# Earlier layernorm statistics in the second layer's expert blocks, and constant loads issued from the sync queue

A Trainium2 kernel in raw Bass, reviewed for correctness before it was run.

## The reference

~~~python
import numpy as np
import jax
import jax.numpy as jnp
def _softmax(x, axis=-1):
    return jax.nn.softmax(x, axis=axis)
def _gelu(x):
    return jax.nn.gelu(x, approximate=True)
def _silu(x):
    return jax.nn.silu(x)
def _sigmoid(x):
    return jax.nn.sigmoid(x)
def _layernorm(x, axis=-1, eps=1e-05):
    m = jnp.mean(x, axis=axis, keepdims=True)
    v = jnp.var(x, axis=axis, keepdims=True)
    return (x - m) / jnp.sqrt(v + eps)
def _scatter_add(tgt, idx, src, axis=0):
    return tgt.at[idx].add(src)
def _segment_sum(src, seg, n):
    return jax.ops.segment_sum(src, seg, n)
kernel_name = 'mk_macaron_d2_jaxref_r8_421d48'
def setup_inputs(seed: int=0):
    np.random.seed(seed)
    _w = jnp.asarray
    def _L0_attn_setup():
        import jax, jax.numpy as jnp
        import numpy as np
        HID = 256
        HEADS = 16
        HD = HID // HEADS
        EPS = 1e-06
        def _heads(x, b, s):
            return x.reshape(b, s, HEADS, HD).transpose(0, 2, 1, 3)
        key = jax.random.key(seed)
        ks = jax.random.split(key, 9)
        s = 1.0 / np.sqrt(HID)
        return {'hidden_states': jax.random.normal(ks[0], (4, 512, HID), jnp.float32), 'q_w': jax.random.normal(ks[1], (HID, HID), jnp.float32) * s, 'q_b': jnp.zeros((HID,), jnp.float32), 'k_w': jax.random.normal(ks[2], (HID, HID), jnp.float32) * s, 'k_b': jnp.zeros((HID,), jnp.float32), 'v_w': jax.random.normal(ks[3], (HID, HID), jnp.float32) * s, 'v_b': jnp.zeros((HID,), jnp.float32), 'o_w': jax.random.normal(ks[4], (HID, HID), jnp.float32) * s, 'o_b': jnp.zeros((HID,), jnp.float32)}
    _L0_attn_in = _L0_attn_setup()
    def _L0_ffn_setup():
        import jax, jax.numpy as jnp
        import numpy as np
        TOP_K = 4
        key = jax.random.key(seed)
        ks = jax.random.split(key, 5)
        H, I, E = (256, 96, 32)
        s = 0.02
        return {'hidden_states': jax.random.normal(ks[0], (1, 128, H), jnp.float32), 'router_w': jax.random.normal(ks[1], (E, H), jnp.float32) * s, 'gate_w': jax.random.normal(ks[2], (E, I, H), jnp.float32) * s, 'up_w': jax.random.normal(ks[3], (E, I, H), jnp.float32) * s, 'down_w': jax.random.normal(ks[4], (E, H, I), jnp.float32) * s}
    _L0_ffn_in = _L0_ffn_setup()
    def _L1_attn_setup():
        import jax, jax.numpy as jnp
        import numpy as np
        T, B, H, N2 = (512, 2, 256, 8)
        def _s4d_kernel(log_dt, A_real_log, A_imag, C_re, C_im, L):
            dt = jnp.exp(log_dt)[:, None]
            A = -jnp.exp(A_real_log) + 1j * A_imag
            dtA = A * dt
            C = (C_re + 1j * C_im) * (jnp.exp(dtA) - 1.0) / A
            vander = jnp.exp(dtA[:, :, None] * jnp.arange(L))
            return 2.0 * jnp.einsum('hn,hnl->hl', C, vander).real
        key = jax.random.key(seed)
        k1, k2, k3, k4, k5 = jax.random.split(key, 5)
        x = jax.random.normal(k1, (T, B, H), dtype=jnp.float32)
        D_param = jax.random.normal(k2, (H,), dtype=jnp.float32)
        u = jax.random.uniform(k3, (H,), dtype=jnp.float32)
        log_dt = u * (jnp.log(0.1) - jnp.log(0.001)) + jnp.log(0.001)
        A_real_log = jnp.full((H, N2), jnp.log(0.5), dtype=jnp.float32)
        A_imag = jnp.broadcast_to(np.pi * jnp.arange(N2, dtype=jnp.float32), (H, N2))
        C_re = jax.random.normal(k4, (H, N2), dtype=jnp.float32)
        C_im = jax.random.normal(k5, (H, N2), dtype=jnp.float32)
        return {'x': x, 'D_param': D_param, 'log_dt': log_dt, 'A_real_log': A_real_log, 'A_imag': A_imag, 'C_re': C_re, 'C_im': C_im}
    _L1_attn_in = _L1_attn_setup()
    def _L1_ffn_setup():
        import jax, jax.numpy as jnp
        import numpy as np
        HIDDEN = 256
        N_EXPERTS = 8
        N_SHARED = 2
        TOP_K = 2
        MOE_FF = 176
        SHARED_FF = N_SHARED * MOE_FF
        SCALE = 2.5
        BATCH, SEQ = (2, 128)
        key = jax.random.key(seed)
        ks = jax.random.split(key, 8)
        s = 0.02
        return {'hidden_states': jax.random.normal(ks[0], (BATCH, SEQ, HIDDEN), jnp.float32), 'gate_w': jax.random.normal(ks[1], (N_EXPERTS, HIDDEN), jnp.float32) * s, 'shared_wg': jax.random.normal(ks[2], (SHARED_FF, HIDDEN), jnp.float32) * s, 'shared_wu': jax.random.normal(ks[3], (SHARED_FF, HIDDEN), jnp.float32) * s, 'shared_wd': jax.random.normal(ks[4], (HIDDEN, SHARED_FF), jnp.float32) * s, 'exp_wg': jax.random.normal(ks[5], (N_EXPERTS, MOE_FF, HIDDEN), jnp.float32) * s, 'exp_wu': jax.random.normal(ks[6], (N_EXPERTS, MOE_FF, HIDDEN), jnp.float32) * s, 'exp_wd': jax.random.normal(ks[7], (N_EXPERTS, HIDDEN, MOE_FF), jnp.float32) * s}
    _L1_ffn_in = _L1_ffn_setup()
    _d = {'L0_attn_hidden_states': _L0_attn_in['hidden_states'], 'L0_attn_q_w': _L0_attn_in['q_w'], 'L0_attn_q_b': _L0_attn_in['q_b'], 'L0_attn_k_w': _L0_attn_in['k_w'], 'L0_attn_k_b': _L0_attn_in['k_b'], 'L0_attn_v_w': _L0_attn_in['v_w'], 'L0_attn_v_b': _L0_attn_in['v_b'], 'L0_attn_o_w': _L0_attn_in['o_w'], 'L0_attn_o_b': _L0_attn_in['o_b'], 'L0_ffn_router_w': _L0_ffn_in['router_w'], 'L0_ffn_gate_w': _L0_ffn_in['gate_w'], 'L0_ffn_up_w': _L0_ffn_in['up_w'], 'L0_ffn_down_w': _L0_ffn_in['down_w'], 'L1_attn_D_param': _L1_attn_in['D_param'], 'L1_attn_log_dt': _L1_attn_in['log_dt'], 'L1_attn_A_real_log': _L1_attn_in['A_real_log'], 'L1_attn_A_imag': _L1_attn_in['A_imag'], 'L1_attn_C_re': _L1_attn_in['C_re'], 'L1_attn_C_im': _L1_attn_in['C_im'], 'L1_ffn_gate_w': _L1_ffn_in['gate_w'], 'L1_ffn_shared_wg': _L1_ffn_in['shared_wg'], 'L1_ffn_shared_wu': _L1_ffn_in['shared_wu'], 'L1_ffn_shared_wd': _L1_ffn_in['shared_wd'], 'L1_ffn_exp_wg': _L1_ffn_in['exp_wg'], 'L1_ffn_exp_wu': _L1_ffn_in['exp_wu'], 'L1_ffn_exp_wd': _L1_ffn_in['exp_wd']}
    _x0 = _d['L0_attn_hidden_states']
    _d['L0_attn_hidden_states'] = jax.random.normal(jax.random.fold_in(jax.random.key(seed), 1), (4, 512, 256), dtype=_x0.dtype)
    del _x0
    return _d
def reference(L0_attn_hidden_states, L0_attn_q_w, L0_attn_q_b, L0_attn_k_w, L0_attn_k_b, L0_attn_v_w, L0_attn_v_b, L0_attn_o_w, L0_attn_o_b, L0_ffn_router_w, L0_ffn_gate_w, L0_ffn_up_w, L0_ffn_down_w, L1_attn_D_param, L1_attn_log_dt, L1_attn_A_real_log, L1_attn_A_imag, L1_attn_C_re, L1_attn_C_im, L1_ffn_gate_w, L1_ffn_shared_wg, L1_ffn_shared_wu, L1_ffn_shared_wd, L1_ffn_exp_wg, L1_ffn_exp_wu, L1_ffn_exp_wd):
    def _L0_attn_ref(hidden_states, q_w, q_b, k_w, k_b, v_w, v_b, o_w, o_b):
        import jax, jax.numpy as jnp
        import numpy as np
        HID = 256
        HEADS = 16
        HD = HID // HEADS
        EPS = 1e-06
        def _heads(x, b, s):
            return x.reshape(b, s, HEADS, HD).transpose(0, 2, 1, 3)
        b, s, _ = hidden_states.shape
        q = _heads(hidden_states @ q_w.T + q_b, b, s)
        k = _heads(hidden_states @ k_w.T + k_b, b, s)
        v = _heads(hidden_states @ v_w.T + v_b, b, s)
        qp = jax.nn.elu(q) + 1.0
        kp = jax.nn.elu(k) + 1.0
        kv = jnp.einsum('bhsd,bhse->bhde', kp, v)
        z = jnp.einsum('bhsd,bhd->bhs', qp, kp.sum(axis=2))[..., None]
        attn = jnp.einsum('bhsd,bhde->bhse', qp, kv) / (z + EPS)
        out = attn.transpose(0, 2, 1, 3).reshape(b, s, HID)
        return out @ o_w.T + o_b
    def _L0_ffn_ref(hidden_states, router_w, gate_w, up_w, down_w):
        import jax, jax.numpy as jnp
        import numpy as np
        TOP_K = 4
        B, S, H = hidden_states.shape
        E = router_w.shape[0]
        x = hidden_states.reshape(-1, H)
        logits = x @ router_w.T
        probs = jax.nn.softmax(logits.astype(jnp.float32), axis=-1)
        rw, sel = jax.lax.top_k(probs, TOP_K)
        rw = rw / jnp.sum(rw, axis=-1, keepdims=True)
        rw = rw.astype(x.dtype)
        def body(acc, expert):
            gw, uw, dw, e = expert
            w_tok = jnp.sum(jnp.where(sel == e, rw, 0.0), axis=-1)
            h = jax.nn.silu(x @ gw.T) * (x @ uw.T)
            y = h @ dw.T
            return (acc + w_tok[:, None] * y, None)
        acc0 = jnp.zeros_like(x)
        out, _ = jax.lax.scan(body, acc0, (gate_w, up_w, down_w, jnp.arange(E)))
        return out.reshape(B, S, H)
    def _L1_attn_ref(x, D_param, log_dt, A_real_log, A_imag, C_re, C_im):
        import jax, jax.numpy as jnp
        import numpy as np
        T, B, H, N2 = (512, 2, 256, 8)
        def _s4d_kernel(log_dt, A_real_log, A_imag, C_re, C_im, L):
            dt = jnp.exp(log_dt)[:, None]
            A = -jnp.exp(A_real_log) + 1j * A_imag
            dtA = A * dt
            C = (C_re + 1j * C_im) * (jnp.exp(dtA) - 1.0) / A
            vander = jnp.exp(dtA[:, :, None] * jnp.arange(L))
            return 2.0 * jnp.einsum('hn,hnl->hl', C, vander).real
        seq_len = x.shape[0]
        residual = x * D_param
        xb = jnp.transpose(x, (1, 2, 0))
        k = _s4d_kernel(log_dt, A_real_log, A_imag, C_re, C_im, seq_len)
        n = 2 * seq_len
        k_f = jnp.fft.rfft(k, n=n)
        x_f = jnp.fft.rfft(xb, n=n)
        out = jnp.fft.irfft(x_f * k_f, n=n)[..., :seq_len]
        return jnp.transpose(out, (2, 0, 1)) + residual
    def _L1_ffn_ref(hidden_states, gate_w, shared_wg, shared_wu, shared_wd, exp_wg, exp_wu, exp_wd):
        import jax, jax.numpy as jnp
        import numpy as np
        HIDDEN = 256
        N_EXPERTS = 8
        N_SHARED = 2
        TOP_K = 2
        MOE_FF = 176
        SHARED_FF = N_SHARED * MOE_FF
        SCALE = 2.5
        BATCH, SEQ = (2, 128)
        B, S, D = hidden_states.shape
        T = B * S
        xf = hidden_states.reshape(T, D)
        scores = jax.nn.sigmoid(xf @ gate_w.T)
        topk_w, topk_idx = jax.lax.top_k(scores, TOP_K)
        topk_w = topk_w / (topk_w.sum(axis=-1, keepdims=True) + 1e-20)
        topk_w = topk_w * SCALE
        shared_out = jax.nn.silu(xf @ shared_wg.T) * (xf @ shared_wu.T) @ shared_wd.T
        h = jax.nn.silu(jnp.einsum('td,efd->etf', xf, exp_wg)) * jnp.einsum('td,efd->etf', xf, exp_wu)
        all_out = jnp.einsum('etf,edf->etd', h, exp_wd)
        picked = all_out[topk_idx, jnp.arange(T)[:, None]]
        routed_out = (topk_w[..., None] * picked).sum(axis=1)
        return (shared_out + routed_out).reshape(B, S, D)
    x = L0_attn_hidden_states
    x = x + 0.5 * _L0_ffn_ref(_layernorm(x, axis=-1), L0_ffn_router_w, L0_ffn_gate_w, L0_ffn_up_w, L0_ffn_down_w)
    x = x + _L0_attn_ref(_layernorm(x, axis=-1), L0_attn_q_w, L0_attn_q_b, L0_attn_k_w, L0_attn_k_b, L0_attn_v_w, L0_attn_v_b, L0_attn_o_w, L0_attn_o_b)
    x = x + 0.5 * _L0_ffn_ref(_layernorm(x, axis=-1), L0_ffn_router_w, L0_ffn_gate_w, L0_ffn_up_w, L0_ffn_down_w)
    x = x + 0.5 * _L1_ffn_ref(_layernorm(x, axis=-1), L1_ffn_gate_w, L1_ffn_shared_wg, L1_ffn_shared_wu, L1_ffn_shared_wd, L1_ffn_exp_wg, L1_ffn_exp_wu, L1_ffn_exp_wd)
    x = x + _L1_attn_ref(_layernorm(x, axis=-1), L1_attn_D_param, L1_attn_log_dt, L1_attn_A_real_log, L1_attn_A_imag, L1_attn_C_re, L1_attn_C_im)
    x = x + 0.5 * _L1_ffn_ref(_layernorm(x, axis=-1), L1_ffn_gate_w, L1_ffn_shared_wg, L1_ffn_shared_wu, L1_ffn_shared_wd, L1_ffn_exp_wg, L1_ffn_exp_wu, L1_ffn_exp_wd)
    return x
_drawn_inputs = setup_inputs
def setup_inputs(seed=0):
    import zlib
    import numpy as np
    out = dict(_drawn_inputs(seed))
    spreads = {'L0_attn_q_b': (0.0, 2.0),
     'L0_attn_k_b': (0.0, 2.0),
     'L0_attn_v_b': (0.0, 0.1),
     'L0_attn_o_b': (0.0, 0.1),
     'L1_attn_A_real_log': (-0.6931471824645996, 0.6)}
    factors = {'L0_attn_q_w': 6.655,
     'L0_attn_k_w': 3.413,
     'L0_ffn_router_w': 8.0,
     'L0_ffn_gate_w': 8.0,
     'L0_ffn_up_w': 8.0,
     'L0_ffn_down_w': 8.0,
     'L1_ffn_gate_w': 4.052,
     'L1_ffn_shared_wg': 4.177,
     'L1_ffn_shared_wu': 4.13,
     'L1_ffn_shared_wd': 4.118,
     'L1_ffn_exp_wg': 3.515,
     'L1_ffn_exp_wu': 3.486,
     'L1_ffn_exp_wd': 3.463}
    for name, (base, spread) in spreads.items():
        noise = np.random.default_rng([zlib.crc32(name.encode()), seed]).standard_normal(out[name].shape)
        drawn = base * np.exp(spread * noise) if base else spread * noise
        out[name] = jnp.asarray(drawn.astype(out[name].dtype))
    for name, factor in factors.items():
        out[name] = (out[name] * factor).astype(out[name].dtype)
    return out
~~~

## The kernel before

This version passed the check below.

Parts that the change does not touch are left out, as marked.

~~~python
from contextlib import ExitStack, nullcontext
from collections import namedtuple
import numpy as np
import concourse.bass as bass
from concourse import mybir
F32 = mybir.dt.float32
F16 = mybir.dt.float16
ALU = mybir.AluOpType
ACT = mybir.ActivationFunctionType
AXX = mybir.AxisListType.X
P = 128
HID = 256
HC = HID // P
NBLK = 4
BLK = 512
TPB = BLK // P
E0, I0, TOP0 = 32, 96, 4
E1, I1, TOP1, SHARED1 = 8, 176, 2, 352
C0 = E0 * I0 // P
C1 = -(-(E1 * I1 + SHARED1) // P)
R1 = E1 + SHARED1 // I1
WCOLS = HC * P + HC * P + HID
QCHUNKS = 2
LATE = C1 + QCHUNKS
UNIT = 1024
UNITS = LATE * WCOLS // UNIT
HEADS, HD = 16, 16
NS4 = 8
EPS = 1e-5
ATT_EPS = 1e-6
XS = 16.0
WS = 64.0
HS = 4.0
XW = 1.0 / (XS * WS)
P_SCALE = HS / (XS * WS)
HALF = 0.5
ROUTE1_SCALE = 2.5
NEVER = -1e30
TAKEN = -3e38
SENT0, SENT1 = 8 - TOP0, 8 - TOP1
LO_ROW = 32
PQB, PDT, PD = 0, 2, 4
PAR, PAI, PCR, PCI = 6, 22, 38, 54
PR0 = 70
PR1 = PR0 + HC * E0
PCOLS = PR1 + HC * E1
Ffn = namedtuple("Ffn", "phase chunks k0 r0 kind late")
def build(nc, x_in, w0_in, late_in, small_in, bias_in, ow_in, pick_in, ident_in, mask_in, routes, out):
    ctx = ExitStack()
    with ctx:
        def sb(name, shape, dt):
            return ctx.enter_context(nc.sbuf_tensor(name, shape, dt))
        def pb(name, shape, dt):
            return ctx.enter_context(nc.psum_tensor(name, shape, dt))
        def sem(name):
            return ctx.enter_context(nc.semaphore(name))
# ... lines 57 to 70 left out
        o_w = sb("o_w", [P, HC, HID], F32)
        ident = sb("ident", [P, P], F32)
        mask = sb("mask", [P, P], F32)
        GH = P // HD
        kvz = sb("kvz", [P, 2, P + GH], F32)
        zr = sb("zr", [P, TPB, 2, GH], F32)
        small = sb("small", [P, PCOLS], F32)
        rt_hi = sb("rt_hi", [P, PCOLS - PR0], F16)
        rt_lo = sb("rt_lo", [P, PCOLS - PR0], F16)
# ... lines 80 to 94 left out
        WORK = 5896
# ... lines 96 to 100 left out
        NSTAGE = 2
        STAGE = 3584
# ... lines 103 to 105 left out
        VW = 2 * (P + 1)
# ... lines 107 to 109 left out
        KR = 2048 + TPB * VW
        k_relu = work[:, KR:KR + 512].rearrange("p (s n) -> p s n", s=2)
        QP = KR + 512
# ... lines 113 to 115 left out
        bias_raw = work[0:64, S4_AT:S4_AT + 3 * HID]
        assert S4_AT + 3 * HID <= WORK and STAGE + UNIT <= S4_AT
        gate_ps = [pb("gate_ps0", [P, 512], F32), pb("gate_ps1", [P, 512], F32)]
        up_ps = [pb("up_ps0", [P, 512], F32), pb("up_ps1", [P, 512], F32)]
# ... lines 120 to 122 left out
        def y_tile(t):
            return y_ps[t // 2][:, (t % 2) * HID:(t % 2 + 1) * HID]
        ld_const = sem("ld_const")
        ld_x0 = sem("ld_x0")
        ld_x1 = sem("ld_x1")
# ... lines 128 to 183 left out
        FFNS = [Ffn(0, C0, 0, 0, 0, True), Ffn(2, C0, 4 * C0, 4, 0, False),
                Ffn(3, C1, 8 * C0, 8, 1, False), Ffn(5, C1, 8 * C0 + 4 * C1, 12, 1, False)]
        ATT_PHASE, S4_PHASE = 1, 4
        SHAPE = {0: (4, 1, 5), 1: (2, 2, 3)}
        TCH = 4
        for kind, chunks in ((0, C0), (1, C1)):
            ti, tp, ri = SHAPE[kind]
            assert ti * tp == TPB and 1 + ti * TCH + ri + 2 == chunks
        W_HI, W_LO = (w0_hi, w1_hi), (w0_lo, w1_lo)
        late_hi = w1_hi[:, :, :].rearrange("p c n -> p (c n)")
        late_lo = w1_lo[:, :, :].rearrange("p c n -> p (c n)")
        NEXP, NTOP = (E0, E1), (TOP0, TOP1)
        ROWS = (E0, R1)
        RT0 = (0, HC * E0)
        def nxt(b):
            return (b + 1) % NBLK if isinstance(b, int) else (b + 1) & (NBLK - 1)
        def odd(b):
# ... lines 201 to 218 left out
        TURN = 2
        ROUTES_AT_START = (0, 5)
        LEAD = 2
        S = {}
# ... lines 223 to 235 left out
        PREP_BANKS = (misc, aux_ps)
        TILE_BANKS = (misc, aux_ps, gate_ps[0], gate_ps[1])
        PAR_A, PAR_T = 2, 10
        def pe_split3(pe, outs, lhs_hi, lhs_lo, rhs_hi, rhs_lo, start, stop, group=True):
            steps = ((lhs_hi, rhs_hi), (lhs_hi, rhs_lo), (lhs_lo, rhs_hi))
            for n, (a, c) in enumerate(steps):
                last = pe.matmul(outs, a, c, start=start and n == 0, stop=stop and n == 2,
                                 skip_group_check=not group)
            return last
        def pe_inner(pe, outs, f, b, c, col):
# ... lines 246 to 258 left out
        def pe_down(pe, f, b, c, par, first=False, final=False):
# ... lines 260 to 265 left out
            for t in range(TPB):
                last = pe_split3(pe, y_tile(t), h_hi[:, par, t * P:(t + 1) * P],
                                 h_lo[:, par, t * P:(t + 1) * P],
                                 hi[:, one(c), w:w + HID], lo[:, one(c), w:w + HID],
                                 first and t % 2 == 0, final, group=False)
            last.then_inc(down_done, 1)
        def pe_transposes(pe, blk, t, slot, routes, bank=misc, banks=1):
            n = TPB * blk + t
            pe.wait_ge(xn_done, n + 1)
            if not (isinstance(n, int) and n < banks):
                pe.wait_ge(xT_lo_done, n + (1 - banks))
            if not (isinstance(routes, int) and routes == 0):
                pe.wait_ge(wT_done, routes)
            for hc in range(HC):
                last = pe.transpose(bank[:, hc * P:(hc + 1) * P], xn[:, slot, hc * P:(hc + 1) * P],
                                    ident[:, :])
            last.then_inc(xT_ps, 1)
        def pe_logits(pe, f, b):
            r, e, o = f.r0 + b, NEXP[f.kind], RT0[f.kind]
            pe.wait_ge(xT_lo_done, TPB * (4 * f.phase + b + 1))
            if not (isinstance(r, int) and r == 0):
                pe.wait_ge(wT_done, r)
            for t in range(TPB):
# ... lines 289 to 295 left out
        def pe_turn_weights(pe, f, b):
            pe.wait_ge(wf_done, f.r0 + b + 1)
            for t in range(TPB):
                last = pe.transpose(misc[0:ROWS[f.kind], t * P:(t + 1) * P], wf[f.kind][:, t, :], ident[:, :])
            last.then_inc(wT_ps, 1)
        def pe_ffn(pe, f):
            ti, tp, ri = SHAPE[f.kind]
            last_c = f.chunks - 1
            def slot(b, c, par, splitting, turn=False):
                if splitting:
                    pe.wait_ge(w_lo_done, c + 2)
                pe_gate_up(pe, f, b, c + 1, par)
                pe_down(pe, f, b, c - 1, par, first=isinstance(c, int) and c == 1)
                if turn:
                    route_ahead(pe, f, b, pe_turn_weights)
            def do(b, splitting):
                nb = 4 * f.phase + b + 1
                slot(b, 1, 0, splitting)
                with pe.Fori(0, ti) as i:
                    for j in range(TCH):
                        if j == 1:
                            for n in range(tp):
                                pe_transposes(pe, nb, i * tp + n, n, f.r0 + b + 1, PREP_BANKS[n], tp)
                        slot(b, i * TCH + (2 + j), (1 + j) % 2, splitting)
                route_ahead(pe, f, b, pe_logits)
                slot(b, 2 + ti * TCH, 1, splitting)
                for c in range(3 + ti * TCH, last_c):
                    slot(b, c, (c + 1) % 2, splitting, turn=c == last_c - TURN)
                with unless_last(pe, b):
                    pe_gate_up(pe, f, b + 1, 0, 0)
# ... lines 326 to 341 left out
        ATT = 4 * ATT_PHASE
        def pe_project_kv(pe, b, tiles):
# ... lines 344 to 346 left out
            for t in tiles:
                n = TPB * b + t
                if not (isinstance(n, int) and n < 2):
                    pe.wait_ge(k_exp, n - 1)
                pe.matmul(bank[t % 2][:, :], pick[:, 0:P], bias16[:, 0:2 * HID],
# ... lines 352 to 359 left out
        def pe_project_q(pe, b):
            for m in range(HC):
                if m == 1 and not isinstance(b, int):
                    pe.wait_ge(attn_done, TPB * b)
                for hc in range(HC):
# ... lines 365 to 369 left out
        Q_BANKS = (up_ps[1], up_ps[0])
        RATIO_BANKS = (up_ps[0], up_ps[1], y_ps[0], y_ps[1])
        TURN_BANKS = (aux_ps, up_ps[0])
        def pe_sums(pe, b):
            pe.wait_ge(k_done, TPB * b + TPB)
            for t in range(TPB):
                for g in range(2):
                    last = pe.matmul(aux_ps[:, g * (P + 1):(g + 1) * (P + 1)],
                                     k_pos[:, t, g * P:(g + 1) * P], v_sb[:, t, g * P:g * P + P + 1],
                                     start=t == 0 and g == 0, stop=t == TPB - 1, skip_group_check=True)
            last.then_inc(sums_ps, 1)
        def pe_ratios(pe, b):
# ... lines 382 to 390 left out
        def pe_turn_ratios(pe, b, t):
# ... lines 392 to 395 left out
            for g in range(2):
                last = pe.transpose(TURN_BANKS[t % 2][:, g * P:(g + 1) * P],
                                    ratio[:, t % 2, g * P:(g + 1) * P], ident[:, :])
            last.then_inc(attn_ps, 1)
        def pe_output(pe, b):
# ... lines 401 to 455 left out
        def _(pe):
            pe.wait_ge(ld_const, CONSTS)
            pe.wait_ge(ready, 1)
            for t in range(TPB):
# ... lines 460 to 491 left out
        def act_weights_T(a, f, b):
            r, rows = f.r0 + b, ROWS[f.kind]
            a.wait_ge(wT_ps, r + 1)
            if not (isinstance(r, int) and r == 0):
                a.wait_ge(wT_out, 16 * r)
            a.activation(wT[0:rows, :], misc[0:rows, 0:BLK], ACT.Copy).then_inc(wT_done, 1)
# ... lines 498 to 510 left out
        def act_ffn(a, f):
            ti, tp, ri = SHAPE[f.kind]
            def do(b, splitting):
                nb = 4 * f.phase + b + 1
                def slot(c, par, split=True, turn=False, late=None):
                    if splitting and split:
                        act_weights_hi(a, c + LEAD, 1 - par)
                    act_silu(a, f, b, c + 1, par)
                    if splitting and (not isinstance(c, int) or c + 4 < C0):
                        act_load_weights(a, c + 4, 1 - par)
                    if late is not None:
                        act_late(a, late)
                    if turn:
                        route_ahead(a, f, b, act_weights_T)
                    act_h_hi(a, f, b, c + 1, par)
                slot(1, 0)
                if splitting:
                    a.dma_start(x[:, 2 * TPB:, :], x_in[:, 2 * TPB:, :]).then_inc(ld_x23, 16)
                with a.Fori(0, ti) as i:
                    if f.late and not splitting:
                        act_load_late(a, b * ti + i - ti)
                    for j in range(TCH):
                        if j == 2:
                            for n in range(tp):
                                act_xT_hi(a, nb, nxt(b), i * tp + n, PREP_BANKS[n])
                        is_late = f.late and not splitting and j == TCH - 1
                        slot(i * TCH + (2 + j), (1 + j) % 2, late=b * ti + i - ti if is_late else None)
                route_ahead(a, f, b, act_route_exp)
# ... lines 539 to 562 left out
            act_h_hi(a, f, 0, 0, 0)
            act_h_hi(a, f, 0, 1, 1)
            each_block(a, f, do)
        def act_project_kv(a, b, tiles):
            for t in tiles:
                n = TPB * b + t
                a.wait_ge(kv_ps_done, n + 1)
                if not (isinstance(b, int) and b == 0):
                    a.wait_ge(sums_ps, b)
                bank = gate_ps[t % 2]
                a.activation(k_pos[:, t, :], bank[:, 0:HID], ACT.Exp, scale=XW)
                if not (isinstance(n, int) and n < 2):
                    a.wait_ge(k_done, n - 1)
                a.activation(k_relu[:, t % 2, :], bank[:, 0:HID], ACT.Relu, scale=XW)
                a.activation(v_sb[:, t, :].rearrange("p (g n) -> p g n", g=2)[:, :, 0:P],
                             bank[:, HID:2 * HID].rearrange("p (g n) -> p g n", g=2), ACT.Copy,
                             scale=XW).then_inc(k_exp, 1)
                act_xT_hi(a, b + (ATT + 1), nxt(b), t)
        def act_project_q(a, b):
            for m in range(HC):
                bias = small[:, PQB + m:PQB + m + 1]
                a.wait_ge(q_ps_done, 2 * b + m + 1)
                a.activation(q_pos[:, m, :], Q_BANKS[m][:, :], ACT.Exp, scale=XW, bias=bias)
                if not (isinstance(b, int) and b + m == 0):
                    a.wait_ge(q_pos_done, 2 * b + m)
                a.activation(q_relu, Q_BANKS[m][:, :], ACT.Relu, scale=XW, bias=bias).then_inc(q_exp, 1)
        def act_turned(a, b, tiles):
            for t in tiles:
                a.wait_ge(attn_ps, TPB * b + t + 1)
                a.wait_ge(o_ps_done, b + 1)
                a.activation(attn[:, :, t * P:(t + 1) * P],
                             TURN_BANKS[t % 2][:, 0:HID].rearrange("p (g n) -> p g n", g=2),
                             ACT.Copy).then_inc(attn_done, 1)
        def act_attention(a, f_next):
            act_project_kv(a, 0, range(TPB))
            act_project_q(a, 0)
            with a.Fori(0, NBLK - 1) as b:
                act_project_kv(a, b + 1, (0, 1, 2))
                act_turned(a, b, (0, 1))
                act_project_kv(a, b + 1, (3,))
                act_turned(a, b, (2, 3))
                act_project_q(a, b + 1)
            act_route_exp(a, f_next, 0)
            act_turned(a, NBLK - 1, range(TPB))
            act_weights_T(a, f_next, 0)
        def act_s4(a):
            base = 4 * S4_PHASE
            with a.Fori(0, NBLK) as b:
                for t in range(TPB):
                    act_xT_hi(a, b + base + 1, nxt(b), t, TILE_BANKS[t])
        @block.scalar
        def _(a):
            a.dma_start(small[:, :], small_in).then_inc(ld_const, 16)
            a.dma_start(ident[:, :], ident_in).then_inc(ld_const, 16)
            for s in (silu_done, h_hi_done):
                a.sem_inc(s, 2)
            a.sem_inc(o_ps_done, 1)
            a.wait_ge(ld_const, CONSTS)
            a.activation(S["dt"], small[:, PDT:PDT + HC], ACT.Exp).then_inc(par_act, 1)
            a.activation(S["are"], small[:, PAR:PAR + 16], ACT.Exp).then_inc(par_act, 1)
            a.wait_ge(par_pool, PAR_A)
            a.activation(S["th"], S["a"], ACT.Tanh, scale=0.5).then_inc(par_act, 1)
            a.wait_ge(par_pool, PAR_T)
            a.activation(S["sin"], S["ang"], ACT.Sin).then_inc(par_act, 1)
            a.activation(S["sh"], S["ang"], ACT.Sin, scale=0.5).then_inc(par_act, 1)
            for t in range(TPB):
                act_xT_hi(a, 0, 0, t, TILE_BANKS[t])
            act_ffn(a, FFNS[0])
            act_attention(a, FFNS[1])
            act_ffn(a, FFNS[1])
            act_ffn(a, FFNS[2])
            act_s4(a)
            act_ffn(a, FFNS[3])
        class Chain:
            def __init__(self, eng, s, base):
                self.eng, self.s, self.n = eng, s, base
            def step(self, ins):
                ins.then_inc(self.s, 1)
                self.n = self.n + 1
            def then(self, ins):
                self.step(ins)
                self.eng.wait_ge(self.s, self.n)
            def then_alone(self, ins):
                self.then(ins)
                self.eng.sem_inc(waited, 1)
        def dve_stats(v, blk, src):
            ch = Chain(v, stats, blk * 4)
            if not (isinstance(blk, int) and blk == 0):
                v.wait_ge(x_done, blk + 1)
            for t in range(TPB):
                ins = v.bn_stats(bn[:, t, :], x[:, one(src * TPB + t), :])
            ch.then_alone(ins)
            for t in range(TPB):
                ins = v.bn_aggr(mv[:, t, :], bn[:, t, :])
            ch.then(ins)
            ch.step(v.tensor_copy(mean[:, one(odd(blk)), :], mv[:, :, 0].unsqueeze(1)))
            ch.step(v.tensor_scalar(ve[:, one(odd(blk)), :], mv[:, :, 1].unsqueeze(1), EPS, 1.0 / (XS * XS), ALU.add,
                                  ALU.mult))
        def dve_normalise(v, blk, src, t, slot, slots=2):
            n = TPB * blk + t
            v.wait_ge(rstd_done, blk + 1)
            mean_flat = mean[:, :, :].rearrange("p s t -> p (s t)")
            rstd_flat = rstd[:, :, :].rearrange("p s t -> p (s t)")
            if not (isinstance(n, int) and n < slots):
                v.wait_ge(xT_ps, n + (1 - slots))
            v.tensor_scalar(xn[:, slot, :], x[:, one(src * TPB + t), :], mean_flat[:, one(odd(blk) * TPB + t)],
# ... lines 669 to 714 left out
                ch.then(v.tensor_scalar(prob, prob, 1.0, None, ALU.add))
                ch.then(v.reciprocal(prob, prob))
            w = wf[kind][:, :, 0:e]
            ch.then(v.scalar_tensor_tensor(w, rb[kind][:, :, 0:e], TAKEN, prob, ALU.is_equal, ALU.mult))
            ch.then(v.tensor_reduce(rsum[:, :], w, AXX, ALU.add))
            if kind == 1:
                ch.then(v.tensor_scalar(rsum[:, :], rsum[:, :], 1e-20, None, ALU.add))
            ch.then(v.reciprocal(rrec[:, :], rsum[:, :]))
            v.scalar_tensor_tensor(w, w, HALF * (1.0 if kind == 0 else ROUTE1_SCALE),
                                   rrec[:, :].unsqueeze(2).to_broadcast([P, TPB, e]), ALU.mult,
                                   ALU.mult).then_inc(wf_done, 1)
        def dve_h_lo(v, f, b, c, par):
            v.wait_ge(h_hi_done, f.k0 + b * f.chunks + c + 3)
            v.tensor_tensor(h_lo[:, par, :], qbuf[:, par, :], h_hi[:, par, :],
                            ALU.subtract).then_inc(h_lo_done, 1)
        def dve_chunk(v, f, b, c, par, lo=True, split=None, late=None):
            k = f.k0 + b * f.chunks + c
            if split is not None:
                dve_weights_lo(v, split, 1 - par)
            v.wait_ge(silu_done, k + 3)
            v.wait_ge(up_done, k + 1)
            v.scalar_tensor_tensor(silu[:, par, :], up_ps[par][:, :], P_SCALE, silu[:, par, :], ALU.mult,
                                   ALU.mult).then_inc(p_done, 1)
            if late is not None:
                dve_late(v, late)
            v.wait_ge(p_done, k + 3)
            v.wait_ge(ld_wrow[par], 16 * k + (32 - 16 * par))
            v.wait_ge(h_hi_done, k + 1)
            v.tensor_tensor(qbuf[:, par, :], silu[:, par, :], wrow[:, par, :], ALU.mult).then_inc(q_done, 1)
            if lo:
                dve_h_lo(v, f, b, c - 1, 1 - par)
        def dve_add_y(v, phase, b, scale, banks=y_ps):
            for m in range(2):
                xs = x[:, bass.ds(b * TPB + 2 * m, 2), :].rearrange("p t n -> p (t n)")
                ins = v.scalar_tensor_tensor(xs, banks[m][:, :], scale, xs, ALU.mult, ALU.add)
            ins.then_inc(x_done, 1)
        def dve_weights_lo(v, n, s):
            v.wait_ge(w_hi_done, n + 1)
            v.scalar_tensor_tensor(w0_lo[:, one(n), :], stage[:, s, :], WS, w0_hi[:, one(n), :],
                                   ALU.mult, ALU.subtract).then_inc(w_lo_done, 1)
        def dve_late(v, n):
            v.wait_ge(w_hi_done, n + (C0 + 1))
            at_n = bass.ds(n * UNIT, UNIT)
            v.scalar_tensor_tensor(late_lo[:, at_n], stage_late, WS, late_hi[:, at_n],
                                   ALU.mult, ALU.subtract).then_inc(w_lo_done, 1)
        def dve_ffn(v, f):
            ti, tp, ri = SHAPE[f.kind]
            def do(b, splitting):
                nb = 4 * f.phase + b + 1
                def slot(c, par, split=True, late=None):
                    dve_chunk(v, f, b, c + 1, par, split=c + LEAD if splitting and split else None, late=late)
                slot(1, 0)
                with v.Fori(0, ti) as i:
                    for j in range(TCH):
                        if j == 0:
                            for n in range(tp):
                                dve_normalise(v, nb, nxt(b), i * tp + n, n, tp)
                        if j == 2:
                            for n in range(tp):
                                dve_xT_lo(v, nb, nxt(b), i * tp + n, PREP_BANKS[n])
                        is_late = f.late and not splitting and j == TCH - 1
                        slot(i * TCH + (2 + j), (1 + j) % 2, late=b * ti + i - ti if is_late else None)
                route_ahead(v, f, b, dve_route_choose)
                slot(2 + ti * TCH, 1)
                route_ahead(v, f, b, dve_route_weigh)
                slot(3 + ti * TCH, 0)
                if f.late and splitting:
                    v.wait_ge(ld_x23, 16)
                dve_stats(v, nb + 1, nxt(nxt(b)))
                for c in range(4 + ti * TCH, f.chunks - 1):
                    slot(c, (c + 1) % 2, c < f.chunks - 2)
                with unless_last(v, b):
                    dve_chunk(v, f, b + 1, 0, 0)
                    dve_chunk(v, f, b + 1, 1, 1)
                if not isinstance(b, int):
                    with v.If(b > NBLK - 2):
                        dve_h_lo(v, f, b, f.chunks - 1, 1)
                        if f.phase == 0:
                            dve_attention_ahead(v)
                        if f.phase in (0, 3):
                            dve_first_tiles(v, 4 * f.phase + 5, 1)
                v.wait_ge(down_done, f.k0 + b * f.chunks + (f.chunks + 2))
                dve_add_y(v, f.phase, b, 1.0 / (HS * WS))
            at_start = f.phase in ROUTES_AT_START
            if f.late:
                dve_weights_lo(v, 0, 0)
            if at_start:
                dve_route_choose(v, f, 0)
            if f.late:
                dve_weights_lo(v, 1, 1)
            if at_start:
                dve_route_weigh(v, f, 0)
            if f.late:
                dve_weights_lo(v, 2, 0)
                v.wait_ge(ld_x1, 16)
                dve_stats(v, 1, 1)
            dve_chunk(v, f, 0, 0, 0, lo=False)
            dve_chunk(v, f, 0, 1, 1)
            each_block(v, f, do)
        def dve_project_kv(v, b, tiles):
            blk = b + (ATT + 1)
            for t in tiles:
                n = TPB * b + t
                v.wait_ge(k_exp, n + 1)
                v.scalar_tensor_tensor(k_pos[:, t, :], k_pos[:, t, :], 1.0, k_relu[:, t % 2, :],
                                       ALU.min, ALU.add).then_inc(k_done, 1)
                dve_xT_lo(v, blk, nxt(b), t)
                if t + 2 < TPB:
                    dve_normalise(v, blk, nxt(b), t + 2, t % 2)
            if tiles[-1] == TPB - 1:
                dve_stats(v, blk + 1, nxt(nxt(b)))
        def dve_project_q(v, b):
            for m in range(HC):
                v.wait_ge(q_exp, 2 * b + m + 1)
                v.scalar_tensor_tensor(q_pos[:, m, :], q_pos[:, m, :], 1.0, q_relu, ALU.min,
                                       ALU.add).then_inc(q_pos_done, 1)
        def dve_sums(v, b):
            v.wait_ge(sums_ps, b + 1)
            w = P + 1
            heads = mask[:, :].rearrange("p (h d) -> p h d", d=HD)[:, :, 0]
            v.tensor_tensor(kvz[:, 0, 0:P], aux_ps[:, 0:P], mask[:, :], ALU.mult)
# ... lines 836 to 865 left out
        def dve_attention(v, f_next):
# ... lines 867 to 870 left out
            with v.Fori(0, NBLK - 1) as b:
                dve_first_tiles(v, b + (ATT + 2), nxt(b + 1))
                dve_sums(v, b)
                dve_project_kv(v, b + 1, (0, 1))
# ... lines 875 to 884 left out
        def dve_s4(v):
# ... lines 886 to 889 left out
            for b in range(NBLK):
                dve_tiles(v, base + b + 1, (b + 1) % NBLK)
                if b < NBLK - 1:
                    dve_stats(v, base + b + 2, (b + 2) % NBLK)
                    dve_first_tiles(v, base + b + 2, (b + 2) % NBLK)
                add(b)
            dve_stats(v, base + NBLK + 1, 1)
        @block.vector
        def _(v):
# ... lines 899 to 906 left out
            ch.step(v.memset(wf[1][:, :, E1:R1], HALF))
            v.wait_ge(ld_const, CONSTS)
            ch.then(v.tensor_scalar(rt_hi[:, :], small[:, PR0:PCOLS], WS, None, ALU.mult))
            ch.then(v.scalar_tensor_tensor(rt_lo[:, :], small[:, PR0:PCOLS], WS, rt_hi[:, :], ALU.mult,
                                           ALU.subtract))
            v.sem_inc(ready, 1)
            v.wait_ge(ld_x0, 16)
            dve_stats(v, 0, 0)
            v.sem_inc(x_done, NBLK)
            dve_first_tiles(v, 0, 0)
# ... lines 917 to 923 left out
        def pool_s4_angles(v):
# ... lines 925 to 930 left out
            assert ch.n == PAR_A
            ch.then(tt(per_state(S["ang0"]), per_state(small[:, PAI:PAI + 16]), dtb, ALU.mult))
            magic = 12582912.0
            ch.then(v.tensor_scalar(S["turn"], S["ang0"], 1.0 / (2 * np.pi), magic, ALU.mult, ALU.add))
# ... lines 935 to 944 left out
        def pool_s4_taps(v):
            ch = Chain(v, par_pool, PAR_T)
            tt = v.tensor_tensor
            ai = small[:, PAI:PAI + 16]
            def inverse(ap):
                ch.then(tt(ap, ap, minus1[:, :], ALU.pow))
# ... lines 951 to 968 left out
                ch.then(tt(S["t2"], aim, bre, ALU.mult))
                ch.then(tt(im, S["t2"], S["t1"], ALU.add))
            ch.then(tt(S["t1"], S["aren"], S["aren"], ALU.mult))
            ch.then(tt(S["t2"], ai, ai, ALU.mult))
            ch.then(tt(S["inv"], S["t1"], S["t2"], ALU.add))
            inverse(S["inv"])
            ch.then(v.tensor_scalar(S["nim"], ai, -1.0, None, ALU.mult))
            product(S["fre"], S["fim"], S["ere"], S["wim"], S["aren"], S["nim"])
            ch.then(tt(S["fre"], S["fre"], S["inv"], ALU.mult))
            ch.then(tt(S["fim"], S["fim"], S["inv"], ALU.mult))
            product(S["cre"], S["cim"], small[:, PCR:PCR + 16], small[:, PCI:PCI + 16], S["fre"], S["fim"])
            for lag in range(NBLK):
                kc = S[f"kc{lag}"]
                terms, halves = per_state(S["cre"]), S["sum4"].rearrange("p (h n) -> p h n", h=HC)
                ch.then(tt(halves[:, :, 0:4], terms[:, :, 0:4], terms[:, :, 4:8], ALU.add))
                ch.then(tt(halves[:, :, 0:2], halves[:, :, 0:2], halves[:, :, 2:4], ALU.add))
                ch.then(tt(kc.unsqueeze(2), halves[:, :, 0:1], halves[:, :, 1:2], ALU.add))
                ch.then(v.tensor_scalar(kc, kc, 2.0 * WS, None, ALU.mult))
                if lag == 0:
                    ch.then(v.tensor_scalar(S["t1"][:, 0:HC], small[:, PD:PD + HC], WS, None, ALU.mult))
                    ch.then(tt(kc, kc, S["t1"][:, 0:HC], ALU.add))
                for hc in range(HC):
                    ch.then(v.tensor_scalar(S["diag"], ident[:, :], kc[:, hc:hc + 1], None, ALU.mult))
                    ch.then(v.tensor_copy(diag_hi[:, lag, hc, :], S["diag"]))
                    ch.then(tt(diag_lo[:, lag, hc, :], S["diag"], diag_hi[:, lag, hc, :], ALU.subtract))
                if lag < NBLK - 1:
                    product(S["nre"], S["nim"], S["cre"], S["cim"], S["wre"], S["wim"])
                    ch.then(v.tensor_copy(S["cre"], S["nre"]))
                    ch.then(v.tensor_copy(S["cim"], S["nim"]))
            v.sem_inc(taps_done, 1)
        @block.gpsimd
        def _(pool):
            def rsqrt(blk):
                pool.wait_ge(stats, 4 * blk + 4)
                pool.tensor_tensor(rstd[:, one(odd(blk)), :], ve[:, one(odd(blk)), :], mhalf[:, :].unsqueeze(1), ALU.pow).then_inc(rstd_done, 1)
            pool.memset(minus1[:, :], -1.0)
            pool.wait_ge(ld_const, CONSTS)
            pool_s4_angles(pool)
            pool.wait_ge(dve_init, 6)
            rsqrt(0)
            rsqrt(1)
            pool_s4_taps(pool)
            with pool.Fori(2, NBLK * 6 + 2) as i:
                rsqrt(i)
        PERIOD, EPERIOD = 6, 8
        assert PERIOD * P == EPERIOD * I0 and C0 % PERIOD == 0
        def pieces_of(c, inner):
            first = c * P // inner
            rows = min(P, (first + 1) * inner - c * P)
            return [(first, rows), (first + 1, P - rows)] if rows < P else [(first, P // 2)] * 2
        @block.sync
        def _(sp):
            sp.dma_start(x[:, 0:TPB, :], x_in[:, 0:TPB, :]).then_inc(ld_x0, 16)
            for s in range(NSTAGE):
                sp.dma_start(stage[:, s, :], w0_in[s]).then_inc(ld_w[s], 16)
            sp.dma_start(x[:, TPB:2 * TPB, :], x_in[:, TPB:2 * TPB, :]).then_inc(ld_x1, 16)
            sp.dma_start(o_w[:, :, :], ow_in).then_inc(ld_att, 16)
            sp.dma_start(mask[:, :], mask_in).then_inc(ld_att, 16)
            sp.dma_start(pick[:, :], pick_in).then_inc(ld_att, 16)
            def wait_alone(s, value):
                sp.wait_ge(s, value)
                sp.sem_inc(waited_sp, 1)
            def spread(f, b, c, par, pieces):
                k = f.k0 + b * f.chunks + c
                wait_alone(q_done, k + 1)
                first = 0
                for e, count in pieces:
                    row = routes[one(odd(b)), one(e), :].rearrange("o p n -> (o p) n")
                    sp.dma_start(wrow[first:first + count, par, :], row.to_broadcast([count, BLK])).then_inc(
                        ld_wrow[par], 16)
                    first += count
            for f in FFNS:
                with sp.Fori(0, NBLK) as b:
                    r = f.r0 + b
                    wait_alone(wT_done, r + 1)
                    sp.dma_start(routes[one(odd(b)), 0:ROWS[f.kind], :].rearrange("o p n -> (o p) n"),
                                 wT[0:ROWS[f.kind], :]).then_inc(wT_out, 16)
                    wait_alone(wT_out, 16 * r + 16)
                    if f.kind == 0:
                        with sp.Fori(0, C0 // PERIOD) as i:
                            for c in range(PERIOD):
                                pieces = [(i * EPERIOD + e, n) for e, n in pieces_of(c, I0)]
                                spread(f, b, i * PERIOD + c, c % 2, pieces)
                    else:
                        for c in range(C1):
                            spread(f, b, c, c % 2, [(min(e, R1 - 1), n) for e, n in pieces_of(c, I1)])
                if f.late:
                    sp.wait_ge(taps_done, 1)
                    sp.dma_start(bias_raw, bias_in.to_broadcast([64, 3 * HID])).then_inc(ld_att, 16)
            base = 4 * 5 + 4
            with sp.Fori(0, NBLK) as b:
                sp.wait_ge(x_done, b + base + 1)
                sp.dma_start(out[:, bass.ds(b * TPB, TPB), :], x[:, bass.ds(b * TPB, TPB), :]).then_inc(
                    stored, 16)
            sp.wait_ge(stored, 16 * NBLK)
CONSTS = 32
def kernel(**inputs):
    import numpy as _np
    import concourse.bacc as _bacc
    from concourse import mybir as _mybir
    from concourse.bass_utils import run_bass_kernel_spmd as _run
    f32 = _np.float32
    a = {k: _np.asarray(v) for k, v in inputs.items()}
    def chunks_of_rows(w, n):
        pad = _np.zeros((n * P - w.shape[0], w.shape[1]), w.dtype)
        w = _np.concatenate([w, pad], 0).reshape(n, P, HC, P)
# ... lines 1075 to 1089 left out
    def halves(v):
        v = v.reshape(HC, P, -1)
        return v.transpose(1, 0, 2).reshape(P, -1)
    small = _np.concatenate([
        halves(a["L0_attn_q_b"]), halves(a["L1_attn_log_dt"]), halves(a["L1_attn_D_param"]),
        halves(a["L1_attn_A_real_log"]), halves(a["L1_attn_A_imag"]), halves(a["L1_attn_C_re"]),
        halves(a["L1_attn_C_im"]), halves(a["L0_ffn_router_w"].T), halves(a["L1_ffn_gate_w"].T)], 1)
    bias = _np.concatenate([a["L0_attn_k_b"], a["L0_attn_v_b"], a["L0_attn_o_b"]]).reshape(1, 3 * HID)
    ow = a["L0_attn_o_w"].T.reshape(HC, P, HID).transpose(1, 0, 2)
    ident = _np.eye(P, dtype=f32)
    mask = _np.kron(_np.eye(P // HD), _np.ones((HD, HD))).astype(f32)
    pick = _np.zeros((64, 2 * P), _np.float16)
    for n, scale in enumerate((XS * WS, 1.0)):
        pick[0, n * P:(n + 1) * P] = pick[LO_ROW, n * P:(n + 1) * P] = scale
    xin = a["L0_attn_hidden_states"].reshape(NBLK * TPB, P, HID).transpose(1, 0, 2)
    given = dict(x=xin, w0=w0, late=late, small=small, bias=bias, ow=ow, pick=pick, ident=ident, mask=mask)
    nc = _bacc.Bacc("TRN2", target_bir_lowering=False, num_devices=1)
    arrays = {f"{n}_dram": _np.ascontiguousarray(v) for n, v in given.items()}
    d = {n: nc.dram_tensor(f"{n}_dram", arrays[f"{n}_dram"].shape,
                           _mybir.dt.from_np(arrays[f"{n}_dram"].dtype), kind="ExternalInput").ap()
         for n in given}
    routes = nc.dram_tensor("routes_dram", (2, E0, BLK), F32, kind="Internal").ap()
    out = nc.dram_tensor("out_0_dram", (P, NBLK * TPB, HID), F32, kind="ExternalOutput").ap()
    build(nc, d["x"], d["w0"], d["late"], d["small"], d["bias"], d["ow"], d["pick"], d["ident"],
          d["mask"], routes, out)
    r = _run(nc, [arrays], core_ids=[0])
    return r.results[0]["out_0_dram"].transpose(1, 0, 2).reshape(NBLK, BLK, HID)
~~~

## The change

The two constant loads, `small` and `ident`, move from the ScalarE queue to the sync queue and are interleaved with the first activation load, so that ScalarE begins without issuing DMAs. In the feed-forward phases of kind 1, the layernorm statistics two blocks ahead are computed right after the first slot of a block instead of near its end. GpSimd then has most of a block to produce `rstd` before VectorE needs it. Kind 0 phases keep the old position.

~~~diff
--- before.py
+++ after.py
@@ -611,10 +611,8 @@
                 for t in range(TPB):
                     act_xT_hi(a, b + base + 1, nxt(b), t, TILE_BANKS[t])
         @block.scalar
         def _(a):
-            a.dma_start(small[:, :], small_in).then_inc(ld_const, 16)
-            a.dma_start(ident[:, :], ident_in).then_inc(ld_const, 16)
             for s in (silu_done, h_hi_done):
                 a.sem_inc(s, 2)
             a.sem_inc(o_ps_done, 1)
             a.wait_ge(ld_const, CONSTS)
@@ -763,8 +761,10 @@
                 nb = 4 * f.phase + b + 1
                 def slot(c, par, split=True, late=None):
                     dve_chunk(v, f, b, c + 1, par, split=c + LEAD if splitting and split else None, late=late)
                 slot(1, 0)
+                if f.kind == 1:
+                    dve_stats(v, nb + 1, nxt(nxt(b)))
                 with v.Fori(0, ti) as i:
                     for j in range(TCH):
                         if j == 0:
                             for n in range(tp):
@@ -777,11 +777,12 @@
                 route_ahead(v, f, b, dve_route_choose)
                 slot(2 + ti * TCH, 1)
                 route_ahead(v, f, b, dve_route_weigh)
                 slot(3 + ti * TCH, 0)
-                if f.late and splitting:
+                if splitting:
                     v.wait_ge(ld_x23, 16)
-                dve_stats(v, nb + 1, nxt(nxt(b)))
+                if not (f.kind == 1):
+                    dve_stats(v, nb + 1, nxt(nxt(b)))
                 for c in range(4 + ti * TCH, f.chunks - 1):
                     slot(c, (c + 1) % 2, c < f.chunks - 2)
                 with unless_last(v, b):
                     dve_chunk(v, f, b + 1, 0, 0)
@@ -1017,9 +1018,11 @@
             rows = min(P, (first + 1) * inner - c * P)
             return [(first, rows), (first + 1, P - rows)] if rows < P else [(first, P // 2)] * 2
         @block.sync
         def _(sp):
+            sp.dma_start(small[:, :], small_in).then_inc(ld_const, 16)
             sp.dma_start(x[:, 0:TPB, :], x_in[:, 0:TPB, :]).then_inc(ld_x0, 16)
+            sp.dma_start(ident[:, :], ident_in).then_inc(ld_const, 16)
             for s in range(NSTAGE):
                 sp.dma_start(stage[:, s, :], w0_in[s]).then_inc(ld_w[s], 16)
             sp.dma_start(x[:, TPB:2 * TPB, :], x_in[:, TPB:2 * TPB, :]).then_inc(ld_x1, 16)
             sp.dma_start(o_w[:, :, :], ow_in).then_inc(ld_att, 16)
~~~

## The check

The check is the build for the chip, then a run in the instruction-level simulator with its race detector on. The run must end, and the outputs must be finite and agree with the reference within bounds. The ways it can end:

A. it passes
B. a data race: two accesses to the same memory (SBUF, PSUM or DRAM) that nothing orders, a PSUM bank conflict among them
C. a semaphore race: a wait that different increments can meet, or an increment or clear that is not ordered with a wait and can change what the wait sees
D. deadlock or hang: instructions wait on each other for ever, whether the build finds the cycle, the simulator stops, or the run times out
E. NaN or inf turns up in an output or on the way
F. wrong values: finite, but they differ from the reference by more than the check allows
G. a read of memory that was never written or still holds another tile's data, or an access out of bounds
H. the build refuses the kernel: no space, an operand or instruction that the hardware rules do not allow, or a check of the builder such as low-precision accumulation
I. the chip stops the program with an error

## The review, before the run

**Least trusted place: `dve_stats(v, nb + 1, nxt(nxt(b)))` now runs before `dve_normalise(v, nb, ...)` in phases 3 and 5.** Previously the `rstd_done` wait for block nb preceded the statistics of nb+1. Each ordering that relied on this needs checking again.

**x, read after write.** The call waits for `x_done >= blk + 1`, which is 4·phase+b+3.
- `x_done` starts at `NBLK` and rises once per block, so at block b it is 4·phase+b+4 before that block's `dve_add_y`. The wait is already met.
- Phase 3, b=0 needs 15 and has 16. Phase 5, b=3 needs 26 and has 27.
- For b=2 the source is block 0, whose add of this phase finished two trips earlier.
- The wait therefore neither blocks nor reads old data.

**ve, write after read.** Statistics nb+1 overwrite the slot that `rsqrt(nb-1)` read. VectorE passed `rstd_done >= nb` in `dve_normalise` of nb-1, one block earlier, so that read is over.
- Phase 3, b=0: nb is 13, and block 12 was normalised in phase 2's last trip.
- Phase 5, b=0: nb is 21, and block 20 was normalised at the end of `dve_s4`.

**mean and rstd.** Both are indexed by `one(odd(blk))`, and `dve_normalise` reads at `odd(blk) * TPB + t`.
- `rsqrt(nb+1)` can now write while block nb is being normalised, but the two touch different slots.
- The slot being rewritten was last read for nb-1. Those reads precede the `stats` increments that release GpSimd, and `dve_xT_lo` of that block followed TensorE's use of the normalised tiles.

**bn and mv.** There is one copy of each, used only by VectorE. `then_alone` and `then` wait on `stats` between dependent steps. The first wait of a new call also covers the last reads of `mv` in the previous call.

**stats semaphore.** VectorE can now raise `stats` past 4·nb+4 before GpSimd has taken that wait.
- All increments come from one in-order engine, so the same increment always reaches the threshold, and the wait is `wait_ge`.
- `xn_done` already behaves this way, since two tiles are normalised back to back when `tp` is 2.
- VectorE cannot run two blocks ahead, because `dve_normalise` of nb still waits for `rstd_done >= nb + 1`.

**Counts.** Each block still makes exactly one call with four increments, in the same block order. The last is block 25, and `pool.Fori(2, NBLK * 6 + 2)` ends at 25. `dve_first_tiles` for 17 at the end of phase 3 still follows statistics 17. There is no new cyclic wait.

**`if splitting`.** Dropping `f.late` has no effect if splitting happens only in the late phase. The slots then split `w0` and ScalarE loads the rest of `x` under the same flag, so it must be so in the version that passed. `ld_x23` is still awaited before statistics 2.

**Constant loads.** Two DMAs add 16 each to `ld_const`, and each visible consumer waits for `CONSTS`, 32, which needs both complete. TensorE, VectorE, ScalarE and GpSimd all have that wait. The order within the queue does not matter. ScalarE's remaining start-up, the `sem_inc` calls, depends on neither load. The sync engine issues these loads without a wait, so it cannot stall there.

**Numerics.** The same instructions see the same values. No shape or dtype changes, and all slots are written before use.

**Residual risk.** `each_block`, `odd` and the tile allocations are not shown. A scratch alias of `bn` or `mv`, or extra register pressure from dynamic indices before the inner loop, cannot be excluded by reading.

Chances: A 0.89, B 0.04, C 0.02, D 0.01, E 0.01, F 0.01, G 0.005, H 0.01, I 0.005.

Forecast: A

## The result

The version passed the check.

## Which parts matter

Each of these was run through the same check:

- the change without its part at lines 615 to 616 (from `a.dma_start(small[:, :], small_in).then_inc(ld_const, 16)`) of the kernel before: failed with a data race ("RaceCondition: Single-core race (core 0) / WRITE(small) without proper synchronization with prior op WRITE(small) that updates ld_const to 16, but this WRITE only waited on ld_const >= 0. Both are SDMA packets (numbered per (queue, engine) ring, over the whole run, in the order their producers registered them): prior is packets on HWDGE queue of SP (qSPDynamicHW) engines 0,1,2,3,4,5,6,7,8,9,10,11,12,13,14,15 (#0 on engine 0); current is packets on HWDGE queue of Activation (qActDynamicHW) engines 0,1,2,3,4,5,6,7,8,9,10,11,12,13,14,15 (#0 on engine 0): di")
- the change without its part at lines 767 to 767 (from `with v.Fori(0, ti) as i:`) of the kernel before: deadlocked ("DeadlockException: Deadlock detected! / simulate(): machine quiescent with 5 timeline(s) still parked — deadlock: /   core 0 I-10088: parked on SemWait { wait: SyncWait { sync_type: semaphore, id: 115, ant_name: Some("rstd_done"), wait_mode: sem_ge_reg, wait_value: None, wait_reg: Some("DVE_tmp_7779") }, receive_overhead_ns: 11 }")
- the change without its part at lines 1021 to 1022 (from `sp.dma_start(x[:, 0:TPB, :], x_in[:, 0:TPB, :]).then_inc(ld_x0, 16)`) of the kernel before: deadlocked ("DeadlockException: Deadlock detected! / simulate(): machine quiescent with 19 timeline(s) still parked — deadlock: /   core 0 I-10345: parked on DeviceAcquire { device: Engine { engine: Activation, component: WAIT_STAGE }, role: OTHER, parts: DeviceParts { mask: 65535, mode: 0 } }")

## Why

**Constant loads.** The sync queue now issues both loads: `sp.dma_start(small[:, :], small_in).then_inc(ld_const, 16)`, and the same for `ident`. Together they raise `ld_const` by 32, which is `CONSTS`. TensorE, VectorE, ScalarE and GpSimd each hold at `wait_ge(ld_const, CONSTS)`. The Trainium skill ("DMA: Bandwidth & Descriptors") says only the full count proves that the data landed, so queue order does not matter here.

Two runs show that removal and addition belong together.
- With the ScalarE loads kept as well, the run failed with `WRITE(small) without proper synchronization`, between a packet on the SP queue and one on the Activation queue.
- With the sync loads left out, it deadlocked. The loads would have stood near the head of the sync program, and ScalarE's `a.wait_ge(ld_const, CONSTS)` stands after its `sem_inc` calls. No shown line would raise `ld_const`. The message names Activation's `WAIT_STAGE`, not the semaphore, so that link is read from the code.

**The early statistics are the only ones for kind 1.** Leaving out the call after `slot(1, 0)` deadlocked on `rstd_done`. By count:
- In phase 3, trip 0, the call for block 14 would come first.
- In trip 1, `dve_normalise` of block 14 waits for `rstd_done` 15.
- GpSimd's `rsqrt(14)` waits for `stats` 60, while `stats` stays at 56.

VectorE therefore waits for GpSimd, and GpSimd waits for increments that VectorE never makes. Keeping both calls would give eight increments per block against a count of four (not run).

**x is ready early.** The call needs `x_done` at 4·phase+b+3. Before that trip's `dve_add_y` the count is 4·phase+b+4. For b = 2 the source is block 0, added two trips before. The earlier position adds no blocking wait.

**Slots of `ve`, `mean` and `rstd`.** Statistics nb+1 reuse the slot of nb-1.
- VectorE passed `v.wait_ge(rstd_done, blk + 1)` for nb-1 in the trip before (at trip 0, in the phase before), so `rsqrt(nb-1)` has finished reading `ve`.
- VectorE's reads of `mean` and `rstd` for nb-1 lie before the `stats` increments that release `rsqrt(nb+1)`.
- Block nb uses the other slot.

One block further ahead, the call would overwrite the mean of nb before `dve_normalise` read it (not run).

**bn and mv.** `then_alone` and `then` wait between dependent steps. The first wait of a call asks for `stats` at 4·blk+1, which includes the previous call's last increments, so the old reads of `mv` are over.

**Why kind 0 keeps the late position.** In phase 0, trip 0, the statistics are of block 2, which ScalarE loads under `ld_x23`. `x_done` was raised by `NBLK` at the start and does not cover that load. The call still follows `v.wait_ge(ld_x23, 16)`. Applied to kind 0, the early position would read `x` ahead of that wait (not run).

**`if splitting`.** No shown line lowers `ld_x23`, so a repeated wait in a later phase would be met at once, whichever phases set `splitting`.

**Not settled.** No run isolates `if splitting` or `if not (f.kind == 1)`, and no timing is shown. `each_block`, `odd` and the allocations of the statistics tiles are left out above, so their share rests on the pass.

## On a chip

The pass does not show whether the earlier statistics or the moved loads save time on a chip; nothing shown measures either. The Trainium skill ("VectorE: DVE Perf Modes") reports that a same-engine read after write without a wait can be stale on the chip; by the code, the dependent steps of `dve_stats` are separated by `stats` waits, and `dve_normalise` reads `mean` after its `rstd_done` wait.

## The review in hindsight

The forecast was right. What decided it was working the early `dve_stats` through with numbers: `x_done` against its threshold, and the double-buffered slot of nb+1 against the last use by nb-1, including the entries to phases 3 and 5. The count of one call per block and the 32 on `ld_const` are what the runs with a part left out bear out: dropping the early call or the sync loads deadlocks, and loading twice races.

One step was right but rested on more than it needed. On `if splitting` the review argued that the flag "must be so in the version that passed", an inference about `each_block`, which is left out above. A shorter closure was in sight: the dropped condition can only add waits on `ld_x23`, which no shown line lowers and whose load ScalarE issues under the same flag. The remark that `xn_done` already behaves the same way also rests on increments in left-out lines, though nothing depended on it.

## What to carry to other kernels

When a producer call moves earlier in a loop, recompute its wait threshold against the semaphore's value at the new place, and check that a wait already passed proves the last use of the buffer slot it rewrites complete. When a call or load is moved by adding it in one place and removing it in another, count its increments per block over all branches: the runs above show a race when a load is made twice and a deadlock when a load or call is missing. Where several DMAs that nothing orders share one semaphore, a wait on it must ask for the full sum of all of them that can be in flight.
